# A change to a kernel

A Trainium2 kernel in raw Bass. Each change is traced through the code before it is run; then its result is given, and at the end why.

## The inputs

From the reference program:

~~~python
kernel_name = 'mk_prb_d1_jaxref_r8_7a434a'
_drawn_inputs = setup_inputs
def setup_inputs(seed: int=0):
    np.random.seed(seed)
    _w = jnp.asarray
    def _L0_attn_setup():
        import jax, jax.numpy as jnp
        import numpy as np
        B, N, D = (8, 128, 512)
        H = 8
        HEAD_DIM = D // H
        E = HEAD_DIM // H
        key = jax.random.key(seed)
        ks = jax.random.split(key, 7)
        s = 0.02
        return {'x': jax.random.normal(ks[0], (B, N, D), dtype=jnp.float32), 'Wqk_w': jax.random.normal(ks[1], (2 * HEAD_DIM, D), dtype=jnp.float32) * s, 'Wqk_b': jnp.zeros((2 * HEAD_DIM,), dtype=jnp.float32), 'Wv_w': jax.random.normal(ks[2], (HEAD_DIM, D), dtype=jnp.float32) * s, 'Wv_b': jnp.zeros((HEAD_DIM,), dtype=jnp.float32), 'Wo_w': jax.random.normal(ks[3], (D, HEAD_DIM), dtype=jnp.float32) * s, 'Wo_b': jnp.zeros((D,), dtype=jnp.float32)}
    _L0_attn_in = _L0_attn_setup()
    def _L0_ffn_setup():
        import jax, jax.numpy as jnp
        import numpy as np
        TOP_K = 2
        key = jax.random.key(seed)
        k0, k1, k2 = jax.random.split(key, 3)
        B, S, D, H, E = (4, 256, 512, 512, 8)
        sc = 1.0 / np.sqrt(D).astype(np.float32)
        x = jax.random.normal(k0, (B, S, D), dtype=jnp.float32)
        W_gate = jax.random.normal(k1, (D, E), dtype=jnp.float32) * sc
        b_gate = jnp.zeros((E,), dtype=jnp.float32)
        W_e = jax.random.normal(k2, (E, D, H), dtype=jnp.float32) * sc
        b_e = jnp.zeros((E, H), dtype=jnp.float32)
        return {'x': x, 'W_gate': W_gate, 'b_gate': b_gate, 'W_e': W_e, 'b_e': b_e}
    _L0_ffn_in = _L0_ffn_setup()
    _d = {'L0_attn_x': _L0_attn_in['x'], 'L0_attn_Wqk_w': _L0_attn_in['Wqk_w'], 'L0_attn_Wqk_b': _L0_attn_in['Wqk_b'], 'L0_attn_Wv_w': _L0_attn_in['Wv_w'], 'L0_attn_Wv_b': _L0_attn_in['Wv_b'], 'L0_attn_Wo_w': _L0_attn_in['Wo_w'], 'L0_attn_Wo_b': _L0_attn_in['Wo_b'], 'L0_ffn_W_gate': _L0_ffn_in['W_gate'], 'L0_ffn_b_gate': _L0_ffn_in['b_gate'], 'L0_ffn_W_e': _L0_ffn_in['W_e'], 'L0_ffn_b_e': _L0_ffn_in['b_e']}
    _x0 = _d['L0_attn_x']
    _d['L0_attn_x'] = jax.random.normal(jax.random.fold_in(jax.random.key(seed), 1), (4, 512, 512), dtype=_x0.dtype)
    del _x0
    return _d
def setup_inputs(seed=0):
    import zlib
    import numpy as np
    out = dict(_drawn_inputs(seed))
    spreads = {'L0_attn_Wqk_b': (0.0, 0.8),
     'L0_attn_Wv_b': (0.0, 0.8),
     'L0_attn_Wo_b': (0.0, 0.1),
     'L0_ffn_b_gate': (0.0, 0.1),
     'L0_ffn_b_e': (0.0, 0.1)}
    factors = {'L0_attn_Wqk_w': 8.0, 'L0_attn_Wv_w': 8.0, 'L0_attn_Wo_w': 8.0}
    for name, (base, spread) in spreads.items():
        noise = np.random.default_rng([zlib.crc32(name.encode()), seed]).standard_normal(out[name].shape)
        drawn = base * np.exp(spread * noise) if base else spread * noise
        out[name] = jnp.asarray(drawn.astype(out[name].dtype))
    for name, factor in factors.items():
        out[name] = (out[name] * factor).astype(out[name].dtype)
    return out
~~~

## The kernel

This version passes the check below. Parts that the changes do not touch are left out, as marked.

~~~python
from contextlib import ExitStack
import concourse.bass as bass
from concourse import mybir
F32 = mybir.dt.float32
F32R = mybir.dt.float32r
BF16 = mybir.dt.bfloat16
I32 = mybir.dt.int32
U32 = mybir.dt.uint32
ALU = mybir.AluOpType
ACT = mybir.ActivationFunctionType
AX = mybir.AxisListType
P = 128
B, N, D = 4, 512, 512
T = B * N
NT = T // P
KC = D // P
H, HE = 8, 8
HD = H * HE
G = 2
HG = H // G
NE, F = 8, 512
PW = 3 * HD + NE
QT = N // P
NS = (2 * T + NE * (P - 1)) // P
NSE = NS + NS % 2
NC = 2 * NT
EPS = 1e-5
VC = HE + 1
RI = 6
RW = 5
RS = 3
LG = 4
K_LAY, Q_LAY = (0, 2, 3, 0), (0, 1, 2, 3)
FREE_0, FREE_1 = NT, 2 * NT
ZERO_AT = FREE_0 + 1
COPY_AT = ZERO_AT, ZERO_AT + 2
SCORES_AT = ZERO_AT + 4
MAX_AT = SCORES_AT + HG * QT // 2 + 1
LAY_AT = FREE_1 + 1
K_AT, Q_AT = LAY_AT + QT - 1, LAY_AT + QT
assert SCORES_AT + H * QT // 2 <= NS and Q_AT < NS - 1
LAG = 2
def attention_and_experts(nc, x, wqk, bqk, wv, bv, wo, bo, wg, bg, we, be, out):
    x_rows = x.rearrange("b n d -> (b n) d")
    out_rows = out.rearrange("b n d -> (b n) d")
    xn_dram = nc.dram_tensor("xn_rows", (T, D), F32).ap()
    y_dram = nc.dram_tensor("expert_rows", (NS * P, F), F32).ap()
    ctx = ExitStack()
    with ctx:
        def sb(name, shape, dt, where=ctx):
            return where.enter_context(nc.sbuf_tensor(name, shape, dt))
        def sem(name):
            return ctx.enter_context(nc.semaphore(name))
        ident = sb("ident", [P, P], F32)
        before = sb("before", [P, P], BF16)
        ones = sb("ones", [P, P], BF16)
        ramp_i = sb("ramp_i", [P, P], I32)
        ramp = sb("ramp", [P, P], F32)
        part_i = sb("part_i", [P, 1], I32)
        part = sb("part", [P, 1], F32)
# ... lines 61 to 67 left out
        gather_i = sb("gather_i", [P, NS], I32)
# ... lines 69 to 71 left out
        top_i = sb("top_i", [P, NT, 8], U32)
        stats = sb("stats", [P, LG, 6], F32)
        mv = sb("mv", [P, NT, 2], F32)
        small = sb("small", [P, 8, NT], F32)
        row_max = sb("row_max", [P, 2, H, QT], F32)
        rows_era = ExitStack()
        row_in = sb("row_in", [P, RI, D], F32, rows_era)
        rows_era.close()
        rout = ExitStack()
        top_f = sb("top_f", [P, NT, 8], F32, rout)
        pick = sb("pick", [P, 2, NT, NE], F32, rout)
        mask = sb("mask", [P, NT + 1, NE], BF16, rout)
        place = sb("place", [P, NT + 1, NE], F32, rout)
        tiles_gt = sb("tiles_gt", [P, NE, NT], F32, rout)
        tri = sb("tri", [P, NE, NE], F32, rout)
        ecol = sb("ecol", [P, 4, NE], F32, rout)
        te_cmp = sb("te_cmp", [P, NS, NE], F32, rout)
        te_f = sb("te_f", [P, NS], F32, rout)
        slot_p = sb("slot_p", [P, 2, NT, NE], F32, rout)
        slot_f = sb("slot_f", [P, 2, NT], F32, rout)
        slot_r = sb("slot_r", [P, 2, 2, NT], I32, rout)
        slot_q = sb("slot_q", [P, 2, NC], F32, rout)
        hot_tile = sb("hot_tile", [P, NC, NSE], F32, rout)
        token_f = sb("token_f", [P, NT], F32, rout)
        rout.close()
        sb("row_in_place", [P, RI, D], F32)
        turned_era = ExitStack()
        t_hi = sb("t_hi", [P, 2, D], F32R, turned_era)
        t_lo = sb("t_lo", [P, 2, D], F32R, turned_era)
        turned_era.close()
        hot_row = sb("hot_row", [P, 3, 4, P], F32R)
        hot_val = sb("hot_val", [P, 3, 4, NSE], F32R)
# ... lines 104 to 111 left out
        lay_0 = sb("lay_0", [P, QT, G * P], F32)
# ... lines 113 to 140 left out
        ps_s = ctx.enter_context(nc.psum_tensor("ps_s", [P, RS, 512], F32))
        ps_t = ctx.enter_context(nc.psum_tensor("ps_t", [P, 2, 512], F32))
        ps_o = ctx.enter_context(nc.psum_tensor("ps_o", [P, 512], F32))
        ps_m = ctx.enter_context(nc.psum_tensor("ps_m", [P, 2, 512], F32))
# ... lines 145 to 147 left out
        pool_step = sem("pool_step")
        dve_step = sem("dve_step")
# ... lines 150 to 168 left out
        experts_known = sem("experts_known")
        hot_ready = sem("hot_ready")
        hot_used = sem("hot_used")
        tokens_found = sem("tokens_found")
        gather_ready = sem("gather_ready")
# ... lines 174 to 183 left out
        k_laid = [sem(f"k_laid{b}") for b in range(B)]
        q_laid = [sem(f"q_laid{b}") for b in range(B)]
# ... lines 186 to 205 left out
        def misc_plan(b, u):
            plan = {0: ([], []),
                    1: ([("o", b - 1, 1)], [("max", 0, 1)] if b == 0 else []),
                    2: ([("k", b + 2, 0)], [("max", b, 1)] if b >= 1 else []),
                    3: ([("turn", b - 1, 0)], [("k", b + 2, 1)]),
                    4: ([("out", b - 1, 0)], [("out", b - 1, 1)]),
                    5: ([("o", b, 0)], [("out", b - 1, 2)]),
                    6: ([("out", b - 1, 3)], [("max", b + 1, 0)]),
                    7: ([("q", b + 2, 0)], [("q", b + 2, 1)])}[u]
            return [[j for j in half if 0 <= j[1] < B] for half in plan]
        FIRST = [("k", 0, 0), ("k", 0, 1), ("q", 0, 0), ("q", 0, 1)]
        def tile_jobs(n):
            return {MAX_AT: [("max", 0, 0)], K_AT: [("k", 1, 0), ("k", 1, 1)], Q_AT: [("q", 1, 0), ("q", 1, 1)]}.get(n, [])
        def tile_scores(n):
            return range(2 * (n - SCORES_AT), 2 * (n - SCORES_AT) + 2) if 0 <= n - SCORES_AT < H * QT // 2 else ()
        LAST = [("o", B - 1, 1), ("turn", B - 1, 0)] + [("out", B - 1, i) for i in range(QT)]
        misc = list(FIRST)
        for n in range(NS):
            misc += tile_jobs(n)
        for b in range(B):
            for u in range(2 * HG):
                for half in misc_plan(b, u):
                    misc += half
        misc += LAST
        misc_no = {job: n for n, job in enumerate(misc)}
        def wait_kept(eng, job):
            m = misc_no[job]
            eng.wait_ge(misc_freed[m % 2], m // 2 + 1)
        def wait_filled(eng, job):
            eng.wait_ge(misc_filled, misc_no[job] + 1)
        def score_bank(n):
            if n < H * QT:
                return (ps_s[:, 2, :], ps_o[:])[n % 2]
            return ps_s[:, n % RS, :]
        def unit_scores(b, u):
            n = 2 * HG * b + u - LAG
            return divmod(n + H, H) if 0 <= n < H * (B - 1) else None
        wp_ps = ps_m[:].rearrange("p a (c n) -> p (a c) n", c=2)[:, :, 0:3 * HD]
        def lay_out(eng, step, steps, b, which, tiles=range(QT)):
            s, first, hi_at, lo_at, laid = ((0, 0.0, (2, 10), 18, q_laid[b]) if which == "q" else
                                            (1, 1.0, (2, 18), 10, k_laid[b]))
            exact = proj[:, QT * b:QT * (b + 1), 0:2 * HD].rearrange("p i (h e s) -> p i h e s", e=HE, s=2)[:, :, :, :, s]
            heads = lay[(Q_LAY if which == "q" else K_LAY)[b]][:].rearrange("p i (h c) -> p i h c", c=32)
            for i in tiles:
                for at in hi_at:
                    eng.tensor_copy(heads[:, i, :, at:at + HE].bitcast(F32R), exact[:, i]).then_inc(step, 1)
                eng.memset(heads[:, i, :, 0:2], first).then_inc(step, 1)
                steps[0] += 3
            eng.wait_ge(step, steps[0])
            for i in tiles:
                eng.tensor_tensor(heads[:, i, :, lo_at:lo_at + HE], exact[:, i], heads[:, i, :, hi_at[0]:hi_at[0] + HE],
                                  ALU.subtract).then_inc(laid, 1)
        block = ctx.enter_context(nc.Block())
        @block.sync
        def _(sp):
            def load_x(i):
                if i >= RI:
                    sp.wait_ge(xn_made, i - RI + 1)
                sp.dma_start(row_in[:, i % RI, :], x_rows[i * P:(i + 1) * P, :]).then_inc(x_in[i % RI], 16)
# ... lines 265 to 273 left out
            def load_w(c):
                if c >= RW:
                    sp.wait_ge(w_lo_made, c - RW + 1)
                e, half = divmod(c, 2)
                src = we[e].rearrange("(c p) h -> p c h", p=P)[:, 2 * half:2 * half + 2, :]
                sp.dma_start(stage[:, c % RW, :, :], src).then_inc(w_in[c % RW], 16)
            for i in range(2, RI):
                load_x(i)
            def row(ap):
                return ap.rearrange("(a d) -> a d", a=1).to_broadcast([P, ap.shape[0]])
# ... lines 284 to 299 left out
            sp.wait_ge(w_hi_made, 2 * NE)
            sp.dma_start(bias_e[:], be.rearrange("(a e) h -> a e h", a=1).to_broadcast([P, NE, F])).then_inc(bias_e_in, 16)
            def load_heads(b, g):
                wait_kept(sp, ("k", b, g))
                if b < 3:
                    sp.wait_ge(heads_zero[b], 2 * (g + 1) - (b == 1))
                    if b == 1:
                        sp.wait_ge(pair_zero, 1)
                else:
                    sp.wait_ge(logits_ready, (b - 2) * 2 * HG * HG)
                for j in range(HG):
                    rows = slice(32 * j, 32 * j + 32)
                    sp.dma_start(k_head[b % 3][rows, g * HG + j, :].bitcast(F32), k_t[b % 2][rows, g, :].bitcast(F32)).then_inc(heads_in[b % 3][g], 16)
# ... lines 313 to 319 left out
            def load_acc(i):
                sp.dma_start(acc[:, i, :], x_rows[i * P:(i + 1) * P, :]).then_inc(acc_in[i], 16)
            def store(i):
                wait_kept(sp, ("out", i // QT, i % QT))
                sp.dma_start(out_rows[i * P:(i + 1) * P, :], res[:, i % 4, :]).then_inc(res_out[i % 4], 16)
            load_heads(1, 1)
            sp.wait_ge(y_made, NS)
            for i in range(QT):
                load_acc(i)
# ... lines 329 to 339 left out
        def _(pool):
            steps = [0]
            def link(ins):
                steps[0] += 1
                ins.then_inc(pool_step, 1)
                pool.wait_ge(pool_step, steps[0])
            link(pool.memset(ident[:], 0.0))
            pool.affine_select(out=ident[:], in_=ident[:], compare_op=ALU.not_equal, fill=1.0, base=0,
# ... lines 348 to 352 left out
            link(pool.iota(ramp_i[:], pattern=[[1, P]], base=0, channel_multiplier=0))
            pool.tensor_copy(ramp[:], ramp_i[:]).then_inc(consts_ready, 1)
            link(pool.iota(part_i[:], pattern=[[0, 1]], base=0, channel_multiplier=1))
            pool.tensor_copy(part[:], part_i[:]).then_inc(consts_ready, 1)
            link(pool.memset(lower[:], 1.0))
            pool.affine_select(out=lower[:], in_=lower[:], compare_op=ALU.is_gt, fill=0.0, base=0,
                               pattern=[[1, NE], [-1, NE]], channel_multiplier=0).then_inc(consts_ready, 1)
            for c in range(2 * NE):
# ... lines 361 to 364 left out
                pool.tensor_tensor(w_split[:, e, 1, cs, :], stage[:, c % RW, :, :], w_split[:, e, 0, cs, :].bitcast(F32),
                                   ALU.subtract).then_inc(w_lo_made, 1)
            pool.wait_ge(w_hi_made, 2 * NE)
            pool.wait_ge(w_lo_made, 2 * NE)
            pool.wait_ge(projected, NT)
            pool.wait_ge(proj_kept, NT)
            link(pool.memset(lay_0[:], 0.0))
            lay_out(pool, pool_step, steps, 0, "k")
            for g in range(G):
                wait_filled(pool, ("k", 0, g))
            lay_out(pool, pool_step, steps, 0, "q")
            for s in range(4):
                pool.wait_ge(xn_out[s], 16 * NT // 4)
            pool.wait_ge(xn_made, NT)
            pool.wait_ge(gather_ready, 1)
            def gather(n):
                if n >= RI:
                    pool.wait_ge(rows_turned, n - RI + 1)
                pool.indirect_dma_start(row_in[:, n % RI, :], None, xn_dram,
                                        bass.IndirectOffsetOnAxis(ap=gather_i[:, n:n + 1], axis=0)).then_inc(rows_in[n % RI], 16)
            for n in range(RI):
                gather(n)
            pool.wait_ge(biases_in, 64)
            pool.tensor_scalar(bias_o[:], bias_o[:], 0.5, None, ALU.mult).then_inc(half_bias, 1)
            pool.wait_ge(half_bias, 1)
            for n in range(NS):
                if n == NS - 1:
                    pool.wait_ge(y_biased, NS)
                    pool.memset(k_head1[:, 2:4, :].bitcast(F32), 0.0).then_inc(heads_zero[1], 1)
                pool.wait_ge(y_relu, n + 1)
                pool.tensor_tensor(row_mid[:, n % 4, :], row_mid[:, n % 4, :], bias_o[:], ALU.add).then_inc(y_done, 1)
                if n + RI < NS:
                    gather(n + RI)
                if n == FREE_1 - 1:
                    pool.wait_ge(y_made, FREE_1)
                    pool.memset(lay_2[:], 0.0).then_inc(lay_zero, 1)
                    pool.memset(lay_1[:], 0.0).then_inc(lay_zero, 1)
            pool.wait_ge(y_made, NS)
            pool.wait_ge(y_biased, NS)
            for hs in (slice(4, 6), slice(6, 8)):
                pool.memset(k_head1[:, hs, :].bitcast(F32), 0.0).then_inc(heads_zero[1], 1)
            for h in range(0, H, 2):
                pool.memset(k_head2[:, h:h + 2, :].bitcast(F32), 0.0).then_inc(heads_zero[2], 1)
            wait_filled(pool, ("max", 0, 1))
            lay_out(pool, pool_step, steps, 3, "k")
            for s in range(4):
                pool.wait_ge(y_out[s], 16 * ((NS - s + 3) // 4))
            def add_rows(i, r, before_it, landed):
                pool.wait_ge(before_it[i], 16)
                pool.indirect_dma_start(acc[:, i, :], None, y_dram,
                                        bass.IndirectOffsetOnAxis(ap=slots_i[:, r, i:i + 1], axis=0),
                                        compute_op=ALU.add).then_inc(landed[i], 16)
            for i in range(NT + 2):
                if i < NT:
# ... lines 419 to 425 left out
        def _(act):
            act.wait_ge(consts_ready, 2)
            def split_w(c):
                e, half = divmod(c, 2)
                act.wait_ge(w_in[c % RW], 16 * (c // RW + 1))
                act.activation(w_split[:, e, 0, 2 * half:2 * half + 2, :], stage[:, c % RW, :, :],
                               ACT.Copy).then_inc(w_hi_made, 1)
            def hi(i):
                act.wait_ge(turned, i + 1)
                if i >= 2:
                    act.wait_ge(projected, i - 1)
                act.activation(t_hi[:, i % 2, :], ps_t[:, i % 2, :], ACT.Copy).then_inc(hi_made, 1)
            def root(g):
                act.wait_ge(var_ready, g + 1)
                act.activation(small[:, 1, LG * g:LG * (g + 1)], small[:, 0, LG * g:LG * (g + 1)], ACT.Sqrt).then_inc(root_ready, 1)
# ... lines 441 to 445 left out
            for i in range(NT):
# ... lines 447 to 450 left out
                if i == 1:
                    act.activation(wo_hi[:], ps_s[:, 2, :], ACT.Copy).then_inc(weights_split, 1)
                if i >= 4:
                    act.wait_ge(turned, i - 3)
# ... lines 455 to 463 left out
            def rows_high(n):
                act.wait_ge(rows_turned, n + 1)
                if n >= 2:
                    act.wait_ge(y_made, n - 1)
                act.activation(t_hi[:, n % 2, :], ps_t[:, n % 2, :], ACT.Copy).then_inc(rows_hi, 1)
            def relu(n):
                act.wait_ge(y_biased, n + 1)
                act.activation(row_mid[:, n % 4, :], row_mid[:, n % 4, :], ACT.Relu, scale=0.5).then_inc(y_relu, 1)
            def keep(kind, b, g):
                m = misc_no[(kind, b, g)]
                act.wait_ge(misc_filled, m + 1)
                if kind == "k":
                    if b >= 2:
                        for part in range(G):
                            act.wait_ge(heads_in[(b - 2) % 3][part], 16 * HG * ((b - 2) // 3 + 1))
                    dst = k_t[b % 2][:, g, :]
                elif kind == "q":
                    if b >= 3:
                        act.wait_ge(logits_ready, HG * 2 * HG * (b - 2))
                    dst = q_t[b % 3][:, g, :]
                elif kind == "max":
                    dst = q_t[b % 3][:, g, :]
                else:
                    if b >= 1:
                        wait_filled(act, ("out", b - 1, QT - 1))
                    dst = o_t[:]
                act.activation(dst, ps_m[:, m % 2, :], ACT.Copy).then_inc(misc_freed[m % 2], 1)
            KEPT = ("k", "q", "max", "turn")
            act.activation(small[:, 7, 0:1], eps_t[:], ACT.Exp).then_inc(exp_table, 1)
            for job in FIRST:
                keep(*job)
            for n in range(NS + 1):
                if n < NS:
                    rows_high(n)
                if n >= 1:
                    relu(n - 1)
                    for job in tile_jobs(n - 1):
                        keep(*job)
            def keep_o(b, g):
                act.wait_ge(pv_done, 2 * HG * b + HG * (g + 1))
                if 2 * b + g >= 2:
                    wait_filled(act, ("o", b - 1, g))
                act.activation(o_sum[:, g, :], ps_o[:], ACT.Copy).then_inc(o_kept, 1)
# ... lines 507 to 529 left out
        def _(dve):
            steps = [0]
            def link(ins):
                steps[0] += 1
                ins.then_inc(dve_step, 1)
                dve.wait_ge(dve_step, steps[0])
            dve.memset(ps_o[:], 0.0).then_inc(dve_step, 1)
            steps[0] += 1
            def moments(g):
                group = range(LG * g, LG * (g + 1))
                for i in group:
                    dve.wait_ge(x_in[i % RI], 16 * (i // RI + 1))
                    dve.bn_stats(stats[:, i % LG, :], row_in[:, i % RI, :]).then_inc(dve_step, 1)
                    steps[0] += 1
                base = steps[0] - LG
                for i in group:
                    dve.wait_ge(dve_step, base + i % LG + 1)
                    dve.bn_aggr(mv[:, i, :], stats[:, i % LG, :]).then_inc(dve_step, 1)
                    steps[0] += 1
# ... lines 549 to 551 left out
            def scales(g):
                ts = slice(LG * g, LG * (g + 1))
                d, r, a, c = (small[:, k, ts] for k in (0, 2, 3, 4))
                dve.wait_ge(var_ready, g + 1)
                dve.wait_ge(root_ready, g + 1)
                link(dve.reciprocal(r, small[:, 1, ts]))
                link(dve.tensor_tensor(a, r, r, ALU.mult))
                link(dve.tensor_tensor(c, a, d, ALU.mult))
                link(dve.tensor_scalar(a, c, -0.5, 1.5, ALU.mult, ALU.add))
                link(dve.tensor_tensor(small[:, 5, ts], r, a, ALU.mult))
                dve.scalar_tensor_tensor(out=small[:, 6, ts], in0=mv[:, ts, 0], scalar=-1.0,
                                         in1=small[:, 5, ts], op0=ALU.mult, op1=ALU.mult).then_inc(norm_ready, 1)
            def low(i):
                dve.wait_ge(hi_made, i + 1)
                if i >= 2:
                    dve.wait_ge(projected, i - 1)
                dve.tensor_tensor(t_lo[:, i % 2, :], ps_t[:, i % 2, :], t_hi[:, i % 2, :].bitcast(F32),
                                  ALU.subtract).then_inc(lo_made, 1)
            def keep_proj(i):
                dve.wait_ge(projected, i + 1)
                if i == 0:
                    dve.wait_ge(biases_in, 64)
                dve.tensor_tensor(proj[:, i, :], ps_s[:, i % 2, 0:PW], bias_p[:], ALU.add).then_inc(proj_kept, 1)
            def top(i):
                dve.wait_ge(proj_kept, i + 1)
                logits = proj[:, i, 3 * HD:PW]
                link(dve.max(top_v[:, i, :], logits))
                dve.max_index(top_i[:, i, :], top_v[:, i, :], logits).then_inc(dve_step, 1)
                steps[0] += 1
            moments(0)
            scales(0)
            dve.wait_ge(weights_turned, 1)
            dve.wait_ge(weights_split, 2)
            dve.tensor_tensor(wp_lo[:, :, 0:3 * HD], wp_ps, wp_hi[:, :, 0:3 * HD].bitcast(F32), ALU.subtract).then_inc(weights_split, 1)
            dve.tensor_tensor(wp_lo[:, :, 3 * HD:PW], gate_w[:], wp_hi[:, :, 3 * HD:PW].bitcast(F32),
                              ALU.subtract).then_inc(weights_split, 1)
            for i in range(NT):
                low(i)
# ... lines 590 to 593 left out
                if i == 1:
                    dve.wait_ge(weights_split, 5)
                    dve.tensor_tensor(wo_lo[:], ps_s[:, 2, :], wo_hi[:].bitcast(F32), ALU.subtract).then_inc(weights_split, 1)
                if i >= 1:
                    keep_proj(i - 1)
                if i >= 1:
                    top(i - 1)
            keep_proj(NT - 1)
            top(NT - 1)
            dve.wait_ge(dve_step, steps[0])
            link(dve.tensor_copy(top_f[:], top_i[:]))
            dve.wait_ge(consts_ready, 6)
            ramp8 = ramp[:, 0:NE].unsqueeze(1).to_broadcast([P, NT, NE])
            for r in range(2):
                ins = dve.tensor_tensor(pick[:, r], ramp8, top_f[:, :, r:r + 1].to_broadcast([P, NT, NE]), ALU.is_equal)
                ins.then_inc(dve_step, 1)
                steps[0] += 1
            dve.memset(mask[:, NT, :], 0.0).then_inc(mask_ready, 1)
            dve.wait_ge(dve_step, steps[0])
            dve.tensor_tensor(mask[:, 0:NT, :], pick[:, 0], pick[:, 1], ALU.add).then_inc(mask_ready, 1)
            link(dve.tensor_scalar(token_f[:], ramp[:, 0:NT], float(P), None, ALU.mult))
            link(dve.tensor_scalar(token_f[:], token_f[:], part[:, 0:1], None, ALU.add))
            dve.wait_ge(counted, 1)
            ps_c = ps_s[:, 0, 0:(NT + 1) * NE].rearrange("p (i e) -> p i e", e=NE)
            thresholds = ramp[:, 0:NT].unsqueeze(1).to_broadcast([P, NE, NT])
            link(dve.scalar_tensor_tensor(out=tiles_gt[:], in0=ps_c[:, NT, :].unsqueeze(2).to_broadcast([P, NE, NT]), scalar=1.0 / P,
                                          in1=thresholds, op0=ALU.mult, op1=ALU.is_gt))
            link(dve.tensor_reduce(ecol[:, 1, :], tiles_gt[:], AX.X, ALU.add))
            link(dve.tensor_tensor(tri[:], lower[:], ecol[:, 1:2, :].to_broadcast([P, NE, NE]), ALU.mult))
            link(dve.tensor_reduce(ecol[:, 2, :], tri[:], AX.X, ALU.add))
            link(dve.tensor_scalar(ecol[:, 0, :], ecol[:, 2, :], float(P), None, ALU.mult))
            link(dve.tensor_tensor(place[:, 0:NT, :], ps_c[:, 0:NT, :], ecol[:, 0:1, :].to_broadcast([P, NT, NE]), ALU.add))
            for r in range(2):
                dve.tensor_tensor(slot_p[:, r], place[:, 0:NT, :], pick[:, r], ALU.mult).then_inc(dve_step, 1)
            steps[0] += 2
            dve.wait_ge(dve_step, steps[0])
            link(dve.tensor_reduce(slot_f[:], slot_p[:], AX.X, ALU.add))
            link(dve.tensor_copy(slots_i[:], slot_f[:]))
            dve.tensor_scalar(slot_r[:, 0], slots_i[:], P - 1, None, ALU.bitwise_and).then_inc(dve_step, 1)
            dve.tensor_scalar(slot_r[:, 1], slots_i[:], P.bit_length() - 1, None, ALU.arith_shift_right).then_inc(dve_step, 1)
            steps[0] += 2
            dve.wait_ge(dve_step, steps[0])
            link(dve.tensor_copy(slot_q[:], slot_r[:].rearrange("p a r i -> p a (r i)")))
            link(dve.tensor_tensor(hot_tile[:], ramp[:, 0:NSE].unsqueeze(1).to_broadcast([P, NC, NSE]),
                                   slot_q[:, 1, :].unsqueeze(2).to_broadcast([P, NC, NSE]), ALU.is_equal))
            for c in range(0, NC, 4):
                at, i = (c // 4) % 3, c % NT
                if c >= 12:
                    dve.wait_ge(hot_used, c // 4 - 2)
                dve.tensor_tensor(hot_val[:, at], hot_tile[:, c:c + 4, :], token_f[:, i:i + 4].unsqueeze(2).to_broadcast([P, 4, NSE]),
                                  ALU.mult).then_inc(hot_ready, 1)
                dve.tensor_tensor(hot_row[:, at], ramp[:].unsqueeze(1).to_broadcast([P, 4, P]),
                                  slot_q[:, 0, c:c + 4].unsqueeze(2).to_broadcast([P, 4, P]), ALU.is_equal).then_inc(hot_ready, 1)
            link(dve.tensor_tensor(ecol[:, 3, :], ecol[:, 1, :], ecol[:, 2, :], ALU.add))
            link(dve.tensor_tensor(te_cmp[:], ecol[:, 3:4, :].to_broadcast([P, NS, NE]),
                                   ramp[:, 0:NS].unsqueeze(2).to_broadcast([P, NS, NE]), ALU.is_le))
            link(dve.tensor_reduce(te_f[:], te_cmp[:], AX.X, ALU.add))
            dve.tensor_scalar(expert_i[:], te_f[:], float(NE - 1), None, ALU.min).then_inc(experts_known, 1)
            dve.wait_ge(tokens_found, 1)
            dve.tensor_copy(gather_i[:], ps_s[:, 1, 0:NS]).then_inc(gather_ready, 1)
            def rows_low(n):
                dve.wait_ge(rows_hi, n + 1)
                dve.tensor_tensor(t_lo[:, n % 2, :], ps_t[:, n % 2, :], t_hi[:, n % 2, :].bitcast(F32),
                                  ALU.subtract).then_inc(rows_lo, 1)
            dve.wait_ge(experts_known, 1)
            dve.wait_ge(bias_e_in, 16)
            def maximum(b, h, i):
                n = QT * (H * b + h) + i
                dve.wait_ge(scores_ready, n + 1)
                if b >= 2 and h == 0 and i == 0:
                    dve.wait_ge(max_laid, 2 * (b - 1))
                dve.tensor_reduce(row_max[:, b % 2, h, i:i + 1], score_bank(n), AX.X, ALU.max).then_inc(max_done, 1)
            def lay_max(b, g):
                dve.wait_ge(max_done, QT * (H * b + HG * (g + 1)))
                dve.wait_ge(q_laid[b], QT)
                mx = row_max[:, b % 2, HG * g:HG * (g + 1), :].rearrange("p h i -> p i h")
                heads = lay[Q_LAY[b]][:].rearrange("p i (h c) -> p i h c", c=32)[:, :, HG * g:HG * (g + 1), :]
                link(dve.tensor_scalar(heads[:, :, :, 0].bitcast(F32R), mx, -1.0, None, ALU.mult))
                dve.scalar_tensor_tensor(out=heads[:, :, :, 1], in0=mx, scalar=-1.0, in1=heads[:, :, :, 0],
                                         op0=ALU.mult, op1=ALU.subtract).then_inc(max_laid, 1)
            for n in range(NS + 1):
                if n < NS:
                    rows_low(n)
                if n >= 1:
# ... lines 678 to 681 left out
                    dve.tensor_tensor(row_mid[:, (n - 1) % 4, :], ps_s[:, (n - 1) % 2, :], bias_e[:, bass.ds(e, 1), :].rearrange("p a h -> p (a h)"),
                                      ALU.add).then_inc(y_biased, 1)
                    if 0 <= n - ZERO_AT < 4:
                        hs = slice(2 * (n - ZERO_AT), 2 * (n - ZERO_AT) + 2)
                        dve.memset(k_head0[:, hs, :].bitcast(F32), 0.0).then_inc(heads_zero[0], 1)
                    for s in tile_scores(n - 1):
                        maximum(0, s // QT, s % QT)
                    if n == MAX_AT:
                        lay_max(0, 0)
                    if 0 <= n - LAY_AT < QT:
                        dve.wait_ge(lay_zero, 2)
                        for which in ("k", "q"):
                            lay_out(dve, dve_step, steps, 1, which, (n - LAY_AT,))
            dve.wait_ge(y_biased, NS)
            dve.memset(k_head1[:, 0:2, :].bitcast(F32), 0.0).then_inc(pair_zero, 1)
            lay_max(0, 1)
            dve.memset(v_ones[:, :, :, HE:VC], float(HD) ** 0.5).then_inc(v_laid, 1)
            for b in range(B):
                ts = slice(QT * b, QT * (b + 1))
                dve.tensor_copy(v_ones[:, ts, :, 0:HE],
                                proj[:, ts, 2 * HD:3 * HD].rearrange("p i (h e) -> p i h e", e=HE)).then_inc(v_laid, 1)
            link(dve.memset(lay_3[:], 0.0))
            lay_out(dve, dve_step, steps, 2, "k")
            wait_filled(dve, ("k", 1, 1))
            lay_out(dve, dve_step, steps, 2, "q")
            def lay_o(b, g):
# ... lines 708 to 715 left out
                for i in range(QT - 1):
                    dve.tensor_tensor(exact[:, i], sums[:, i, :, 0:HE], o_inv[:, i, :].unsqueeze(2).to_broadcast([P, HG, HE]), ALU.mult).then_inc(dve_step, 1)
                    steps[0] += 1
                i = QT - 1
                dve.tensor_tensor(exact[:, i], sums[:, i, :, 0:HE], o_inv[:, i, :].unsqueeze(2).to_broadcast([P, HG, HE]), ALU.mult).then_inc(misc_freed[m % 2], 1)
                dve.wait_ge(dve_step, steps[0])
                dve.wait_ge(misc_freed[m % 2], m // 2 + 1)
                link(dve.tensor_copy(o_tok[:, :, cs].bitcast(F32R), o_exact[:, :, cs]))
                dve.tensor_tensor(o_tok[:, :, HD + g * HG * HE:HD + (g + 1) * HG * HE], o_exact[:, :, cs],
                                  o_tok[:, :, cs], ALU.subtract).then_inc(o_laid, 1)
            def result(b, i):
                n = QT * b + i
                m = misc_no[("out", b, i)]
                dve.wait_ge(yb_in[n], 16)
                if n >= 4:
                    dve.wait_ge(res_out[n % 4], 16 * (n // 4))
                dve.wait_ge(misc_filled, m + 1)
                dve.tensor_tensor(res[:, n % 4, :], ps_m[:, m % 2, :], acc[:, n, :], ALU.add).then_inc(misc_freed[m % 2], 1)
            def serve(jobs):
                for kind, b, g in jobs:
                    if kind == "o":
                        lay_o(b, g)
                    elif kind == "out":
                        result(b, g)
# ... lines 740 to 752 left out
        def _(pe):
# ... lines 754 to 763 left out
            def turn(i):
                pe.wait_ge(xn_made, i + 1)
                if i >= 2:
                    pe.wait_ge(lo_made, i - 1)
                for c in range(KC):
                    mm = pe.transpose(ps_t[:, i % 2, c * P:(c + 1) * P], row_mid[:, i % 4, c * P:(c + 1) * P], ident[:])
                mm.then_inc(turned, 1)
# ... lines 771 to 789 left out
            def fill(kind, b, g):
                m = misc_no[(kind, b, g)]
                if m >= 2:
                    pe.wait_ge(misc_freed[m % 2], m // 2)
                bank = ps_m[:, m % 2, :]
                if kind in ("k", "q", "max"):
                    if kind == "k":
                        pe.wait_ge(k_laid[b], QT)
                    elif kind == "q":
                        pe.wait_ge(q_laid[b], QT)
                    else:
                        pe.wait_ge(max_laid, 2 * b + g + 1)
                    src = lay[(K_LAY if kind == "k" else Q_LAY)[b]]
                    for i in range(QT):
                        mm = pe.transpose(bank[:, i * P:(i + 1) * P], src[:, i, g * P:(g + 1) * P], ident[:])
                elif kind == "o":
                    pe.wait_ge(o_kept, 2 * b + g + 1)
                    for i in range(QT):
                        mm = pe.transpose(bank[:, i * P:(i + 1) * P], o_sum[:, g, i * P:(i + 1) * P], ident[:])
                elif kind == "turn":
                    pe.wait_ge(o_laid, 2 * b + 2)
                    for i in range(QT):
                        mm = pe.transpose(bank[:, i * P:(i + 1) * P], o_tok[:, i, :], ident[:])
                else:
                    wait_kept(pe, ("turn", b, 0))
                    ts = slice(g * P, (g + 1) * P)
                    pe.matmul(bank, o_t[:, ts], wo_hi[:], start=True, stop=False)
                    mm = pe.matmul(bank, o_t[:, ts], wo_lo[:], start=False, stop=True)
                mm.then_inc(misc_filled, 1)
# ... lines 819 to 831 left out
            def logits(b, u, j):
                g, kt = divmod(u, QT)
                n = HG * (2 * HG * b + u) + j
                if n >= 2:
                    pe.wait_ge(exp_done, n - 1)
                if kt == 0 and j == 0:
                    wait_kept(pe, ("max", b, g))
                pe.matmul(ps_t[:, n % 2, :], k_head[b % 3][:, g * HG + j, kt * P:(kt + 1) * P], q_t[b % 3][:, g, :],
                          start=True, stop=True).then_inc(logits_ready, 1)
# ... lines 841 to 855 left out
            pe.matmul(counts[:, :, :], before[:], mask[:, :, :], start=True, stop=False)
            for i in range(NT):
                later = NT - i
                mm = pe.matmul(counts[:, i + 1:NT + 1, :], ones[:], mask[:, i:i + 1, :].to_broadcast([P, later, NE]),
                               start=False, stop=(i == NT - 1))
            mm.then_inc(counted, 1)
            for job in FIRST[:2]:
                fill(*job)
            for c in range(NC):
                if c % 4 == 0:
                    pe.wait_ge(hot_ready, 2 * (c // 4 + 1))
                at = (c // 4) % 3, c % 4
                mm = pe.matmul(ps_s[:, 1, 0:NSE], hot_row[:, at[0], at[1], :], hot_val[:, at[0], at[1], :], start=(c == 0), stop=(c == NC - 1))
                if c % 4 == 3 and c < NC - 1:
                    mm.then_inc(hot_used, 1)
            mm.then_inc(tokens_found, 1)
            for job in FIRST[2:]:
                fill(*job)
            def turn_rows(n):
                pe.wait_ge(rows_in[n % RI], 16 * (n // RI + 1))
                if n >= 2:
                    pe.wait_ge(rows_lo, n - 1)
                for c in range(KC):
                    mm = pe.transpose(ps_t[:, n % 2, c * P:(c + 1) * P], row_in[:, n % RI, c * P:(c + 1) * P], ident[:])
                mm.then_inc(rows_turned, 1)
            pe.wait_ge(experts_known, 1)
            pe.wait_ge(w_hi_made, 2 * NE)
            pe.wait_ge(w_lo_made, 2 * NE)
            turn_rows(0)
            for n in range(NS):
# ... lines 886 to 902 left out
                for job in tile_jobs(n):
                    fill(*job)
            pe.wait_ge(rows_lo, NS)
            for b in range(B):
                for u in range(2 * HG):
# ... lines 908 to 923 left out
_INS = ['L0_attn_x', 'L0_attn_Wqk_w', 'L0_attn_Wqk_b', 'L0_attn_Wv_w', 'L0_attn_Wv_b', 'L0_attn_Wo_w', 'L0_attn_Wo_b',
        'L0_ffn_W_gate', 'L0_ffn_b_gate', 'L0_ffn_W_e', 'L0_ffn_b_e']
_OUTS = [((B, N, D), 'float32')]
def kernel(**inputs):
# ... lines 928 to 933 left out
    for name in _INS:
        a = _np.ascontiguousarray(inputs[name])
        arrays[f"in_{name}_dram"] = a
        args.append(nc.dram_tensor(f"in_{name}_dram", a.shape, _mybir.dt.from_np(a.dtype), kind="ExternalInput").ap())
    for i, (shape, dtype) in enumerate(_OUTS):
        dt = _mybir.dt.from_np(_np.dtype(dtype))
        args.append(nc.dram_tensor(f"out_{i}_dram", shape, dt, kind="ExternalOutput").ap())
# ... lines 941 to 944 left out
~~~

## The check

Each version is built for the chip and then run in the instruction-level simulator with its race detector on. The run must end, and the outputs must be finite and agree with the reference within bounds. A version can fail by a data race, a semaphore race, a deadlock, NaN or inf, wrong values, a read of memory that it has not written, or a refusal by the build. The simulator fills memory that was never written with NaN and refuses most reads of bytes that still belong to an earlier tile.

## Change 1, to the kernel above

~~~diff
--- before.py
+++ after.py
@@ -32,12 +32,13 @@
 LG = 4
 K_LAY, Q_LAY = (0, 2, 3, 0), (0, 1, 2, 3)
 FREE_0, FREE_1 = NT, 2 * NT
+K0_AT, Q0_AT = 6, 10
 ZERO_AT = FREE_0 + 1
 COPY_AT = ZERO_AT, ZERO_AT + 2
 SCORES_AT = ZERO_AT + 4
 MAX_AT = SCORES_AT + HG * QT // 2 + 1
 LAY_AT = FREE_1 + 1
-K_AT, Q_AT = LAY_AT + QT - 1, LAY_AT + QT
+K_AT, Q_AT = LAY_AT + 1, LAY_AT + 2
 assert SCORES_AT + H * QT // 2 <= NS and Q_AT < NS - 1
 LAG = 2
 def attention_and_experts(nc, x, wqk, bqk, wv, bv, wo, bo, wg, bg, we, be, out):
@@ -78,7 +79,7 @@
         row_in = sb("row_in", [P, RI, D], F32, rows_era)
         rows_era.close()
         rout = ExitStack()
-        top_f = sb("top_f", [P, NT, 8], F32, rout)
+        top_f = sb("top_f", [P, 2, NT], F32, rout)
         pick = sb("pick", [P, 2, NT, NE], F32, rout)
         mask = sb("mask", [P, NT + 1, NE], BF16, rout)
         place = sb("place", [P, NT + 1, NE], F32, rout)
@@ -91,7 +92,6 @@
         slot_f = sb("slot_f", [P, 2, NT], F32, rout)
         slot_r = sb("slot_r", [P, 2, 2, NT], I32, rout)
         slot_q = sb("slot_q", [P, 2, NC], F32, rout)
-        hot_tile = sb("hot_tile", [P, NC, NSE], F32, rout)
         token_f = sb("token_f", [P, NT], F32, rout)
         rout.close()
         sb("row_in_place", [P, RI, D], F32)
@@ -213,13 +213,12 @@
                     6: ([("out", b - 1, 3)], [("max", b + 1, 0)]),
                     7: ([("q", b + 2, 0)], [("q", b + 2, 1)])}[u]
             return [[j for j in half if 0 <= j[1] < B] for half in plan]
-        FIRST = [("k", 0, 0), ("k", 0, 1), ("q", 0, 0), ("q", 0, 1)]
         def tile_jobs(n):
-            return {MAX_AT: [("max", 0, 0)], K_AT: [("k", 1, 0), ("k", 1, 1)], Q_AT: [("q", 1, 0), ("q", 1, 1)]}.get(n, [])
+            return {K0_AT: [("k", 0, 0), ("k", 0, 1)], Q0_AT: [("q", 0, 0), ("q", 0, 1)], MAX_AT: [("max", 0, 0)], K_AT: [("k", 1, 0), ("k", 1, 1)], Q_AT: [("q", 1, 0), ("q", 1, 1)]}.get(n, [])
         def tile_scores(n):
             return range(2 * (n - SCORES_AT), 2 * (n - SCORES_AT) + 2) if 0 <= n - SCORES_AT < H * QT // 2 else ()
         LAST = [("o", B - 1, 1), ("turn", B - 1, 0)] + [("out", B - 1, i) for i in range(QT)]
-        misc = list(FIRST)
+        misc = []
         for n in range(NS):
             misc += tile_jobs(n)
         for b in range(B):
@@ -241,20 +240,18 @@
             n = 2 * HG * b + u - LAG
             return divmod(n + H, H) if 0 <= n < H * (B - 1) else None
         wp_ps = ps_m[:].rearrange("p a (c n) -> p (a c) n", c=2)[:, :, 0:3 * HD]
-        def lay_out(eng, step, steps, b, which, tiles=range(QT)):
+        def lay_out(eng, step, steps, b, which):
             s, first, hi_at, lo_at, laid = ((0, 0.0, (2, 10), 18, q_laid[b]) if which == "q" else
                                             (1, 1.0, (2, 18), 10, k_laid[b]))
             exact = proj[:, QT * b:QT * (b + 1), 0:2 * HD].rearrange("p i (h e s) -> p i h e s", e=HE, s=2)[:, :, :, :, s]
             heads = lay[(Q_LAY if which == "q" else K_LAY)[b]][:].rearrange("p i (h c) -> p i h c", c=32)
-            for i in tiles:
-                for at in hi_at:
-                    eng.tensor_copy(heads[:, i, :, at:at + HE].bitcast(F32R), exact[:, i]).then_inc(step, 1)
-                eng.memset(heads[:, i, :, 0:2], first).then_inc(step, 1)
-                steps[0] += 3
+            for at in hi_at:
+                eng.tensor_copy(heads[:, :, :, at:at + HE].bitcast(F32R), exact).then_inc(step, 1)
+            eng.memset(heads[:, :, :, 0:2], first).then_inc(step, 1)
+            steps[0] += 3
             eng.wait_ge(step, steps[0])
-            for i in tiles:
-                eng.tensor_tensor(heads[:, i, :, lo_at:lo_at + HE], exact[:, i], heads[:, i, :, hi_at[0]:hi_at[0] + HE],
-                                  ALU.subtract).then_inc(laid, 1)
+            eng.tensor_tensor(heads[:, :, :, lo_at:lo_at + HE], exact, heads[:, :, :, hi_at[0]:hi_at[0] + HE],
+                              ALU.subtract).then_inc(laid, 1)
         block = ctx.enter_context(nc.Block())
         @block.sync
         def _(sp):
@@ -368,11 +365,6 @@
             pool.wait_ge(w_lo_made, 2 * NE)
             pool.wait_ge(projected, NT)
             pool.wait_ge(proj_kept, NT)
-            link(pool.memset(lay_0[:], 0.0))
-            lay_out(pool, pool_step, steps, 0, "k")
-            for g in range(G):
-                wait_filled(pool, ("k", 0, g))
-            lay_out(pool, pool_step, steps, 0, "q")
             for s in range(4):
                 pool.wait_ge(xn_out[s], 16 * NT // 4)
             pool.wait_ge(xn_made, NT)
@@ -387,6 +379,7 @@
             pool.wait_ge(biases_in, 64)
             pool.tensor_scalar(bias_o[:], bias_o[:], 0.5, None, ALU.mult).then_inc(half_bias, 1)
             pool.wait_ge(half_bias, 1)
+            link(pool.memset(lay_0[:], 0.0))
             for n in range(NS):
                 if n == NS - 1:
                     pool.wait_ge(y_biased, NS)
@@ -395,6 +388,11 @@
                 pool.tensor_tensor(row_mid[:, n % 4, :], row_mid[:, n % 4, :], bias_o[:], ALU.add).then_inc(y_done, 1)
                 if n + RI < NS:
                     gather(n + RI)
+                if n == 1:
+                    lay_out(pool, pool_step, steps, 0, "k")
+                if n == K0_AT + 1:
+                    wait_filled(pool, ("k", 0, 1))
+                    lay_out(pool, pool_step, steps, 0, "q")
                 if n == FREE_1 - 1:
                     pool.wait_ge(y_made, FREE_1)
                     pool.memset(lay_2[:], 0.0).then_inc(lay_zero, 1)
@@ -490,8 +488,6 @@
                 act.activation(dst, ps_m[:, m % 2, :], ACT.Copy).then_inc(misc_freed[m % 2], 1)
             KEPT = ("k", "q", "max", "turn")
             act.activation(small[:, 7, 0:1], eps_t[:], ACT.Exp).then_inc(exp_table, 1)
-            for job in FIRST:
-                keep(*job)
             for n in range(NS + 1):
                 if n < NS:
                     rows_high(n)
@@ -601,18 +597,13 @@
             keep_proj(NT - 1)
             top(NT - 1)
             dve.wait_ge(dve_step, steps[0])
-            link(dve.tensor_copy(top_f[:], top_i[:]))
+            link(dve.tensor_copy(top_f[:], top_i[:, :, 0:2].rearrange("p i r -> p r i")))
             dve.wait_ge(consts_ready, 6)
-            ramp8 = ramp[:, 0:NE].unsqueeze(1).to_broadcast([P, NT, NE])
-            for r in range(2):
-                ins = dve.tensor_tensor(pick[:, r], ramp8, top_f[:, :, r:r + 1].to_broadcast([P, NT, NE]), ALU.is_equal)
-                ins.then_inc(dve_step, 1)
-                steps[0] += 1
+            link(dve.tensor_tensor(pick[:], ramp[:, 0:NE].unsqueeze(1).unsqueeze(1).to_broadcast([P, 2, NT, NE]),
+                                   top_f[:].unsqueeze(3).to_broadcast([P, 2, NT, NE]), ALU.is_equal))
             dve.memset(mask[:, NT, :], 0.0).then_inc(mask_ready, 1)
-            dve.wait_ge(dve_step, steps[0])
             dve.tensor_tensor(mask[:, 0:NT, :], pick[:, 0], pick[:, 1], ALU.add).then_inc(mask_ready, 1)
-            link(dve.tensor_scalar(token_f[:], ramp[:, 0:NT], float(P), None, ALU.mult))
-            link(dve.tensor_scalar(token_f[:], token_f[:], part[:, 0:1], None, ALU.add))
+            link(dve.tensor_scalar(token_f[:], ramp[:, 0:NT], float(P), part[:, 0:1], ALU.mult, ALU.add))
             dve.wait_ge(counted, 1)
             ps_c = ps_s[:, 0, 0:(NT + 1) * NE].rearrange("p (i e) -> p i e", e=NE)
             thresholds = ramp[:, 0:NT].unsqueeze(1).to_broadcast([P, NE, NT])
@@ -623,10 +614,7 @@
             link(dve.tensor_reduce(ecol[:, 2, :], tri[:], AX.X, ALU.add))
             link(dve.tensor_scalar(ecol[:, 0, :], ecol[:, 2, :], float(P), None, ALU.mult))
             link(dve.tensor_tensor(place[:, 0:NT, :], ps_c[:, 0:NT, :], ecol[:, 0:1, :].to_broadcast([P, NT, NE]), ALU.add))
-            for r in range(2):
-                dve.tensor_tensor(slot_p[:, r], place[:, 0:NT, :], pick[:, r], ALU.mult).then_inc(dve_step, 1)
-            steps[0] += 2
-            dve.wait_ge(dve_step, steps[0])
+            link(dve.tensor_tensor(slot_p[:], place[:, 0:NT, :].unsqueeze(1).to_broadcast([P, 2, NT, NE]), pick[:], ALU.mult))
             link(dve.tensor_reduce(slot_f[:], slot_p[:], AX.X, ALU.add))
             link(dve.tensor_copy(slots_i[:], slot_f[:]))
             dve.tensor_scalar(slot_r[:, 0], slots_i[:], P - 1, None, ALU.bitwise_and).then_inc(dve_step, 1)
@@ -634,23 +622,20 @@
             steps[0] += 2
             dve.wait_ge(dve_step, steps[0])
             link(dve.tensor_copy(slot_q[:], slot_r[:].rearrange("p a r i -> p a (r i)")))
-            link(dve.tensor_tensor(hot_tile[:], ramp[:, 0:NSE].unsqueeze(1).to_broadcast([P, NC, NSE]),
-                                   slot_q[:, 1, :].unsqueeze(2).to_broadcast([P, NC, NSE]), ALU.is_equal))
-            for c in range(0, NC, 4):
-                at, i = (c // 4) % 3, c % NT
-                if c >= 12:
+            for c in range(NC):
+                at, i = ((c // 4) % 3, c % 4), c % NT
+                if c >= 12 and c % 4 == 0:
                     dve.wait_ge(hot_used, c // 4 - 2)
-                dve.tensor_tensor(hot_val[:, at], hot_tile[:, c:c + 4, :], token_f[:, i:i + 4].unsqueeze(2).to_broadcast([P, 4, NSE]),
-                                  ALU.mult).then_inc(hot_ready, 1)
-                dve.tensor_tensor(hot_row[:, at], ramp[:].unsqueeze(1).to_broadcast([P, 4, P]),
-                                  slot_q[:, 0, c:c + 4].unsqueeze(2).to_broadcast([P, 4, P]), ALU.is_equal).then_inc(hot_ready, 1)
+                dve.tensor_scalar(hot_val[:, at[0], at[1], :], ramp[:, 0:NSE], slot_q[:, 1, c:c + 1], token_f[:, i:i + 1],
+                                  ALU.is_equal, ALU.mult).then_inc(hot_ready, 1)
+                dve.tensor_scalar(hot_row[:, at[0], at[1], :], ramp[:], slot_q[:, 0, c:c + 1], None, ALU.is_equal).then_inc(hot_ready, 1)
+            dve.wait_ge(tokens_found, 1)
+            dve.tensor_copy(gather_i[:], ps_s[:, 1, 0:NS]).then_inc(gather_ready, 1)
             link(dve.tensor_tensor(ecol[:, 3, :], ecol[:, 1, :], ecol[:, 2, :], ALU.add))
             link(dve.tensor_tensor(te_cmp[:], ecol[:, 3:4, :].to_broadcast([P, NS, NE]),
                                    ramp[:, 0:NS].unsqueeze(2).to_broadcast([P, NS, NE]), ALU.is_le))
             link(dve.tensor_reduce(te_f[:], te_cmp[:], AX.X, ALU.add))
             dve.tensor_scalar(expert_i[:], te_f[:], float(NE - 1), None, ALU.min).then_inc(experts_known, 1)
-            dve.wait_ge(tokens_found, 1)
-            dve.tensor_copy(gather_i[:], ps_s[:, 1, 0:NS]).then_inc(gather_ready, 1)
             def rows_low(n):
                 dve.wait_ge(rows_hi, n + 1)
                 dve.tensor_tensor(t_lo[:, n % 2, :], ps_t[:, n % 2, :], t_hi[:, n % 2, :].bitcast(F32),
@@ -665,7 +650,7 @@
                 dve.tensor_reduce(row_max[:, b % 2, h, i:i + 1], score_bank(n), AX.X, ALU.max).then_inc(max_done, 1)
             def lay_max(b, g):
                 dve.wait_ge(max_done, QT * (H * b + HG * (g + 1)))
-                dve.wait_ge(q_laid[b], QT)
+                dve.wait_ge(q_laid[b], 1)
                 mx = row_max[:, b % 2, HG * g:HG * (g + 1), :].rearrange("p h i -> p i h")
                 heads = lay[Q_LAY[b]][:].rearrange("p i (h c) -> p i h c", c=32)[:, :, HG * g:HG * (g + 1), :]
                 link(dve.tensor_scalar(heads[:, :, :, 0].bitcast(F32R), mx, -1.0, None, ALU.mult))
@@ -688,10 +673,10 @@
                         maximum(0, s // QT, s % QT)
                     if n == MAX_AT:
                         lay_max(0, 0)
-                    if 0 <= n - LAY_AT < QT:
+                    if n == LAY_AT:
                         dve.wait_ge(lay_zero, 2)
                         for which in ("k", "q"):
-                            lay_out(dve, dve_step, steps, 1, which, (n - LAY_AT,))
+                            lay_out(dve, dve_step, steps, 1, which)
             dve.wait_ge(y_biased, NS)
             dve.memset(k_head1[:, 0:2, :].bitcast(F32), 0.0).then_inc(pair_zero, 1)
             lay_max(0, 1)
@@ -794,9 +779,9 @@
                 bank = ps_m[:, m % 2, :]
                 if kind in ("k", "q", "max"):
                     if kind == "k":
-                        pe.wait_ge(k_laid[b], QT)
+                        pe.wait_ge(k_laid[b], 1)
                     elif kind == "q":
-                        pe.wait_ge(q_laid[b], QT)
+                        pe.wait_ge(q_laid[b], 1)
                     else:
                         pe.wait_ge(max_laid, 2 * b + g + 1)
                     src = lay[(K_LAY if kind == "k" else Q_LAY)[b]]
@@ -859,18 +844,13 @@
                 mm = pe.matmul(counts[:, i + 1:NT + 1, :], ones[:], mask[:, i:i + 1, :].to_broadcast([P, later, NE]),
                                start=False, stop=(i == NT - 1))
             mm.then_inc(counted, 1)
-            for job in FIRST[:2]:
-                fill(*job)
             for c in range(NC):
-                if c % 4 == 0:
-                    pe.wait_ge(hot_ready, 2 * (c // 4 + 1))
+                pe.wait_ge(hot_ready, 2 * (c + 1))
                 at = (c // 4) % 3, c % 4
                 mm = pe.matmul(ps_s[:, 1, 0:NSE], hot_row[:, at[0], at[1], :], hot_val[:, at[0], at[1], :], start=(c == 0), stop=(c == NC - 1))
                 if c % 4 == 3 and c < NC - 1:
                     mm.then_inc(hot_used, 1)
             mm.then_inc(tokens_found, 1)
-            for job in FIRST[2:]:
-                fill(*job)
             def turn_rows(n):
                 pe.wait_ge(rows_in[n % RI], 16 * (n // RI + 1))
                 if n >= 2:
~~~

### Trace

1. The hunks in order.
   - Constants: K0_AT=6 and Q0_AT=10 are new; K_AT and Q_AT become LAY_AT+1 and LAY_AT+2.
   - `top_f` becomes [P,2,NT]; `hot_tile` is removed from the `rout` scope, which moves `token_f` down.
   - `FIRST` is removed; its four jobs enter `tile_jobs`. `misc` starts empty.
   - `lay_out`: three wide step ops and one subtract per call, so `laid` counts 1, not QT.
   - Pool: the `lay_0` memset moves after `half_bias`; the batch 0 layouts move to n=1 and n=7.
   - Activation: the loop over `FIRST` goes.
   - Vector: one op for `pick`, one for `token_f`, one for `slot_p`; per-chunk `hot_val` and `hot_row`; the `gather_i` copy moves ahead of `ecol[:,3]`, `te_cmp`, `te_f`, `expert_i`.
   - Vector `lay_max` waits `q_laid` 1; batch 1 is laid out whole at n=LAY_AT.
   - PE: `k_laid`/`q_laid` waits become 1, `hot_ready` is awaited per chunk, and the `FIRST` fills go.

2. Constants. T=2048, NT=16, NS=(4096+1016)//128=39, NSE=40, NC=32. ZERO_AT=17, SCORES_AT=21, MAX_AT=21+8+1=30, LAY_AT=33, K_AT=34, Q_AT=35. The assertion reads 21+16=37 <= 39 and 35 < 38; it holds. The keys 6, 10, 30, 34, 35 are distinct, so no dictionary entry is lost.

3. Does the new misc order agree on every engine? The list is k00,k01 (tile 6), q00,q01 (tile 10), max00 (30), k10,k11 (34), q10,q11 (35). The numbers are the old ones, 0 to 8. PE fills by `tile_jobs(n)`; Activation keeps by `tile_jobs(n - 1)` after `relu(n - 1)`. Both follow the list, so the parity banks and `misc_freed` counts match.

4. Can the later batch 0 layout deadlock? Pool lays "k" at n=1, after `y_relu` 2. PE needs `k_laid[0]` at tile 6. Pool's n=1 needs only tile 1 and `gather(7)`, which needs `rows_turned` 2. At n=7 Pool waits for `("k", 0, 1)`, filled by PE at tile 6; then q is laid, needed at tile 10. Pool reaches n=7 from `y_relu` 8, available before tile 10. Neither wait points forward. `lay_0` is zeroed and linked before the loop, and the q overwrite follows both k fills. It closes.

5. Does the batch 1 layout hang? Vector at n=33 waits `lay_zero` 2; Pool gives that at n=31 after `y_relu` 32 and `y_made` 32. `y_biased` 32 comes from Vector's n=32, already passed. PE fills k1 at tile 34 and needs `k_laid[1]` 1, given at Vector's n=33, which needs tile 32. No cycle appears in the printed lines.

6. `lay_out` counts: two copies plus one memset increment `step` three times, and `steps[0] += 3`. The subtract increments `laid` once, matching all three changed waits. The wide operands of the copies and the subtract have [P, 4, 8, 8]: three free dims. The Trainium skill's scalar-operand page describes the tensor-tensor layout as three 3-D patterns, and its SBUF page carries partitions in a separate channel count, so three free dims fit. `pick` and `slot_p` at [P,2,16,8] are of the same rank.

7. Vector arithmetic. `top_f[:, r, i]` takes `top_i[:, i, r]`; broadcast over NE and compared with the ramp, this gives the former `pick[:, r, i, e]`. `mask[:, NT]` is independent of it, and `link` orders `pick` ahead of the sum. `token_f` = ramp*128 + part in one op, with fp32 pointer `part`. `slot_p` repeats `place` over r. Values are unchanged.

8. The hot loop. For c=0: `hot_val[0,0]` = (ramp == slot_q[1,0]) * token_f[0], `hot_row[0,0]` = (ramp == slot_q[0,0]); `hot_ready` reaches 2, and PE waits 2*(0+1). At c=12 Vector waits `hot_used` 12//4-2=1, so group 0 has been consumed before its slot is reused. At c=31 the count is 64 and PE waits 64. At c=28 it waits 5, and PE gives 7 in all. It closes.

9. The moved `gather_i` copy. Question: what does `gather_ready` release, and do the four ops now behind it still own their bytes? Pool runs
   `pool.wait_ge(gather_ready, 1)` then `for n in range(RI): gather(n)`, each writing `row_in[:, n % RI, :]` by DMA. For n < 6 there is no `rows_turned` wait. The other waits are `xn_out`, `xn_made`, `projected`, `proj_kept`, weight counts and Pool's own `pool_step` links, all about earlier phases. `experts_known` is not awaited by Pool in any printed line before the gathers.

10. Whose bytes are they? `row_in` is entered in `rows_era`, closed, and `rout` is opened at the freed base; after `rout.close()`, `row_in_place` of the same size reserves the range. So the `rout` tensors overlay `row_in`. Per-partition offsets: `top_f` 0-128, `pick` to 1152, `mask` (17*8*2=272) to 1424, `place` (544) to 1968, `tiles_gt` to 2480, `tri` to 2736, `ecol` to 2864, `te_cmp` (39*8*4=1248) to 4112, `te_f` (156) to 4268. A `row_in` slot is 2048 bytes: slot 1 is 2048-4096, slot 2 is 4096-6144. `ecol` and most of `te_cmp` lie in slot 1; `te_f` lies in slot 2. Small alignment padding would not move them out of the 12288-byte range.

11. The order in the new code. Vector executes `dve.tensor_copy(gather_i[:], ...).then_inc(gather_ready, 1)`, then `link(... ecol[:, 3, :], ecol[:, 1, :], ecol[:, 2, :] ...)`, `te_cmp`, `te_f`, then `expert_i` reading `te_f`. Once `gather_ready` is 1, Pool may issue `gather(1)` and `gather(2)`, whose writes cover `ecol`, `te_cmp` and `te_f`. Nothing makes them wait for these Vector ops, and no Vector op waits for `rows_in`. In the old order all four stood before the increment of `gather_ready` on Vector's strict FIFO queue, and Vector also waited at `tokens_found`. That protection is lost.

12. Could a hidden chain order them? A DMA waits only on its issuing sequencer, as the Trainium skill's DMA page states, and the issuer's printed waits precede Vector's chain. The later `pe.wait_ge(experts_known, 1)` guards PE's reads, not Pool's first six gathers. The conflict stands: DMA writes against Vector reads and writes of the same SBUF bytes, on every schedule unordered. If the DMA landed early, `expert_i` would come from token rows, but the race is met first.

13. Other places, briefly. `ps_s[:, 1]` is read by the `gather_i` copy; PE's tile work waits on `experts_known`, now after the copy, so the bank is safe. `ps_s[:, 0]` was read before the hot loop. PE's `project` lines are left out, but nothing there bears on the finding.

14. Forecast: operand forms, counts and waits close, leaving one fault, certain by program order: `gather(1)` and `gather(2)` against `ecol`, `te_cmp` and `te_f`. The race detector should report a data race between the gather DMA and Vector's expert-table ops.

Verdict before the run: it fails with a data race (chance of passing: 5 in 100).

### Result

The version failed with a data race.

~~~text
RaceCondition: Single-core race (core 0)
WRITE(row_in) without proper synchronization with prior op READ(ecol) which is DVE instruction #211, but this WRITE is only synchronized with DVE instructions through #210. The current op is SDMA packets on SWDGE queue 0 (qPoolDynamic) engines 0,1,2,3,4,5,6,7,8,9,10,11,12,13,14,15 (#1 on engine 0).
Prior Instruction I-1930 : DVE TensorTensor out=[dt.float32@ecol_set+24:[[32, 128], [1, 8]]] in=[dt.float32@ecol_set+8:[[32, 128], [1, 8]], dt.float32@ecol_set+16:[[32, 128], [1, 8]]] op=AluOpType.add  update:S[dve_step]++1
Current Instruction I-415 :  PL DMACopy out=[dt.float32@row_in_set+512:[[3072, 128], [1, 512]]] in=[dt.float32@xn_rows_set:[[512, 2048], [1, 512]], dt.int32@gather_i_set+1:[[39, 128], [1, 1]], R[Pool_last_index_413]] queue=qPoolDynamic mode=Copy oob_is_err=True cce_op=AluOpType.bypass single_packet=False ant_dge_precooked=False  update:S[rows_in1]+=16
~~~

## Trying a fix

Steps 9 to 11 found this fault. `ecol` add is DVE #211 and #210 is the `gather_i` copy raising `gather_ready`; `row_in_set+512` is slot 1, written by `gather(1)`. The repair tried puts the last reads of `ecol`, `te_cmp` and `te_f` ahead of that increment, by moving the copy back.

~~~diff
--- before.py
+++ after.py
@@ -630,6 +630,4 @@
                                   ALU.is_equal, ALU.mult).then_inc(hot_ready, 1)
                 dve.tensor_scalar(hot_row[:, at[0], at[1], :], ramp[:], slot_q[:, 0, c:c + 1], None, ALU.is_equal).then_inc(hot_ready, 1)
-            dve.wait_ge(tokens_found, 1)
-            dve.tensor_copy(gather_i[:], ps_s[:, 1, 0:NS]).then_inc(gather_ready, 1)
             link(dve.tensor_tensor(ecol[:, 3, :], ecol[:, 1, :], ecol[:, 2, :], ALU.add))
             link(dve.tensor_tensor(te_cmp[:], ecol[:, 3:4, :].to_broadcast([P, NS, NE]),
@@ -637,4 +635,6 @@
             link(dve.tensor_reduce(te_f[:], te_cmp[:], AX.X, ALU.add))
             dve.tensor_scalar(expert_i[:], te_f[:], float(NE - 1), None, ALU.min).then_inc(experts_known, 1)
+            dve.wait_ge(tokens_found, 1)
+            dve.tensor_copy(gather_i[:], ps_s[:, 1, 0:NS]).then_inc(gather_ready, 1)
             def rows_low(n):
                 dve.wait_ge(rows_hi, n + 1)
~~~

All accesses to the overlaid scratch tensors now precede the increment of `gather_ready`, as in the passing kernel. PE may see `experts_known` before the copy, but `turn_rows(0)` still waits for a gather, hence for `gather_ready`, so `ps_s[:, 1]` stays safe. No count or space changes. The remaining risk is a later fault hidden by the early stop: the moved batch 0 layouts, the shorter batch 1 layout or left-out waits. Their printed counts close. Chance of passing: 88 in 100.

The patched version passed the check.

The pass confirms that the race is gone and that the moved batch 0 and batch 1 layouts agree with the check; the patched version was not run on a chip. The patch cures the fault. It gives up one part of the change, the early `gather_i` copy, and with it the overlap of the first gathers with the expert-table ops. An `experts_known` wait on Pool before `gather(1)` is another place to mend (not run), since slot 0 holds none of the late operands.

## Why change 1 failed

A DMA engine does not wait on semaphores, and any semaphore wait happens on the issuing sequencer, as the DMA page of the Trainium skill says; and an increment vouches only for the op that carries it and for what is ordered before that op. In the passing kernel the four table ops preceded the `gather_i` copy, so `gather_ready` covered them.

A chip is exposed too (not run). A gather landing early would change the expert table, and a late `te_cmp` or `te_f` write would spoil a gathered row.

The trace in hindsight. The forecast was right. Steps 9 to 11 decided it: no `experts_known` wait before the gathers, the byte offsets, and the four ops now behind the increment.

One detail in step 11 misleads, and is false if "that protection" takes in the wait: "Vector also waited at `tokens_found`. That protection is lost." The wait still stands directly before the copy in the changed code; only the place of the four ops changed.

The result settles that the build accepts the operand forms of steps 6 and 7. The patched version keeps the counts and waits of steps 3 to 8 and passes, so they hold. Step 13's order of `experts_known` after the copy no longer applies to it: there the bank is kept safe by the `rows_in` wait in `turn_rows(0)`. Step 13 also says of the omitted `project` lines that "nothing there bears on the finding"; that rested on unseen code.

To carry over. When an increment is moved ahead of other ops on its engine, list what its waiter then reads and writes and compare those bytes, aliased scopes included, with every tensor the overtaken ops still read or write. Where they overlap and at least one side writes, some other wait must order the two.
